# A change to a kernel

A Trainium2 kernel in Tile. Each change is traced through the code before it is run; then its result is given, and at the end why.

## The inputs

From the reference program:

~~~python
kernel_name = 'mk_gnn_resnorm_d1_gnn_r8_608c05'
~~~

The reference program's inputs, by name, type and shape:

~~~text
x: float32 [6250, 256]
src: int32 [200000]
dst: int32 [200000]
L0_gnn_W_gc: float32 [256, 256]
L0_gnn_b_gc: float32 [256]
L0_gnn_W_res: float32 [256, 256]
L0_gnn_b_res: float32 [256]
L0_gnn_Wg: float32 [256, 64]
L0_gnn_bg: float32 [64]
L0_gnn_w1: float32 [64, 256, 512]
L0_gnn_b1: float32 [64, 512]
L0_gnn_w2: float32 [64, 512, 256]
L0_gnn_b2: float32 [64, 256]
L0_gnn_gamma: float32 [256]
L0_gnn_beta: float32 [256]
~~~

## The kernel

This version passes the check below. Parts that the changes do not touch are left out, as marked.

~~~python
from contextlib import ExitStack
import concourse.bass as bass
import concourse.tile as tile
from concourse import mybir
from concourse.bass import ds
from concourse.masks import make_identity
from concourse._compat import with_exitstack
F32 = mybir.dt.float32
F32R = mybir.dt.float32r
BF16 = mybir.dt.bfloat16
FP16 = mybir.dt.float16
I32 = mybir.dt.int32
# ... lines 13 to 16 left out
PSUM = bass.MemoryType.PSUM
# ... lines 18 to 22 left out
N = 6250
TP = 125
NT = N // TP
D = 256
H = 512
E = 64
# ... lines 29 to 31 left out
NE = 200000
NGR = 1568
NGU = -(-NE // 128)
WIN = 128
# ... lines 36 to 57 left out
SYNCED = mybir.DependencyInfo(mybir.DependencyClass.Sync, mybir.DependencyReason.DATA)
def _node(g):
    return N * min(1.0, g * 128 / NE) ** 2
def _plan():
# ... lines 62 to 72 left out
    while 16.0 + 1.03 * (pe + (NGU - g) * 0.265) < (NGU - g) * 1.6:
        best = None
        for w in range(2, 11):
            for k in range(1, 12):
                n = 1
                while fits(g, k, w, n + 1):
# ... lines 79 to 84 left out
                if best is None or c / (n * k) < best[0]:
                    best = (c / (n * k), k, w, n)
        _, k, w, n = best
        dense.append((g, k, w, n))
# ... lines 89 to 91 left out
    while g < NGU:
        k = 1
        while g + k < NGU and span(g, k + 1) <= WIN:
            k += 1
        gather.append((g, k))
        g += k
    return dense, gather, pe
DENSE, GATHER, DENSE_PE = _plan()
GD = GATHER[0][0]
ND = len(DENSE)
WMAX = max(c[2] for c in DENSE)
NPM = -(-max(c[3] for c in DENSE) // 8) * 8
NC = ND + len(GATHER)
LG = -(-GD // 32) * 32
LANES = 36
APART = [c[1] * 128 * (N * max(_node(c[0]), 0.5)) ** 0.5 >= NE for c in DENSE]
# ... lines 108 to 112 left out
def gnn_moe_kernel(ctx, tc, x_in, src, dst, bases, nexts, firsts, parts, lasts, W_gc, b_gc, W_res, b_res, Wg, bg, w1, b1, w2, b2,
                   gamma, beta, out):
    nc = tc.nc
    V, S, G, T = nc.vector, nc.scalar, nc.gpsimd, nc.tensor
    def floor_div(o, v, by):
        V.tensor_scalar(o, v, 1.0 / by, 0.5 / by - 0.5, op0=ALU.mult, op1=ALU.add)
        V.tensor_scalar(o, o, MAGIC, MAGIC, op0=ALU.add, op1=ALU.subtract)
    def node_rows(ap, t0, n):
        return ap[t0 * TP:(t0 + n) * TP, :].rearrange("(t p) d -> p t d", p=TP)
    def node_dma(eng, to_sbuf, tile_ap, rows):
        for a, b in ((0, 112), (112, TP)):
            if to_sbuf:
                eng.dma_start(out=tile_ap[a:b], in_=rows[a:b])
            else:
                eng.dma_start(out=rows[a:b], in_=tile_ap[a:b])
    def bcast_rows(ap, n):
        return ap.rearrange("(o d) -> o d", o=1).to_broadcast([n, ap.shape[0]])
    def f32(ap):
        return ap.bitcast(F32)
    dram = ctx.enter_context(tc.tile_pool(name="dram", bufs=1, space=DRAM))
# ... lines 133 to 135 left out
    x_dram = dram.tile([N, D], F32, name="x_dram")
    mis_dram = dram.tile([128, NGR], F32, name="mis_dram")
    y_dram = dram.tile([2 * N + 128 * COLS, D], F32, name="y_dram")
    const = ctx.enter_context(tc.tile_pool(name="const", bufs=1))
# ... lines 140 to 145 left out
    for a in range(0, NT * WMAX, 128):
        b = min(a + 128, NT * WMAX)
        V.tensor_scalar(iota_h[:, a:b, :], iota_f[:, :b - a, None].to_broadcast([128, b - a, 2]), float(a), None,
                        op0=ALU.add)
    iota_2 = const.tile([128, 128, 2], BF16, name="iota_2")
    V.tensor_copy(iota_2, iota_f[:, :, None].to_broadcast([128, 128, 2]))
# ... lines 152 to 154 left out
    top = const.tile([TP, NT, 2], F32, name="top")
    topi = const.tile([TP, NT, 2], U32, name="topi")
    bsum = const.tile([TP, D], F32, name="bsum")
    wgate = const.tile([128, 2, E], F32, name="wgate")
    bgate = const.tile([TP, E], F32, name="bgate")
    with tc.tile_pool(name="edges", bufs=1) as ep, ExitStack() as later:
# ... lines 161 to 166 left out
        places = ep.tile([ND, NPM], I32, name="places")
# ... lines 168 to 174 left out
        for c, (g0, k, w, n) in enumerate(DENSE):
            a = g0
            while a < g0 + k * n:
# ... lines 178 to 180 left out
                cuts.append((a, b, w))
                a = b
        def pairs(t, c0, n, m):
            return t[:, c0:c0 + n].rearrange("p (c r) -> p c r", r=2)[:, :, None, :] \
                .to_broadcast([128, n // 2, m, 2])
        def hot_pairs(o, t, c0, n, m):
            V.tensor_tensor(o, pairs(t, c0, n, m),
                            iota_2[:, None, :m, :].to_broadcast([128, n // 2, m, 2]), ALU.is_equal)
# ... lines 189 to 194 left out
        with tc.tile_pool(name="late", bufs=1) as lp, tc.tile_pool(name="both", bufs=2) as bp, \
                tc.tile_pool(name="deg", bufs=1) as dp, tc.tile_pool(name="hot", bufs=2) as hp, \
# ... lines 197 to 215 left out
            G.dma_start(out=first, in_=firsts.to_broadcast([128, NC]))
            base = dp.tile([128, GD], F32, name="base")
            G.dma_start(out=base, in_=bases.to_broadcast([128, GD]))
            V.memset(key[:, GD - 1:], 0.0)
            part = dp.tile([128, 2, ND], F32, name="part")
            G.dma_start(out=part, in_=parts.rearrange("p (k c) -> p k c", k=2))
            G.dma_start(out=okc, in_=lasts.to_broadcast([128, ND]))
            G.dma_start(out=following[:, :GD], in_=nexts.to_broadcast([128, GD]))
            state = {}
            def load(t):
                if t < NT and t % 2 == 0:
                    state[t] = ld.tile([TP, 2, D], F32, name="f", bufs=3)
                    node_dma(nc.sync, True, state[t], node_rows(x_in, t, 2))
# ... lines 229 to 238 left out
            for c, (g0, k, w, n) in enumerate(DENSE):
                if c == ND - 1 or DENSE[c + 1][2] != w:
                    G.memset(wide[:, DENSE[a][0]:g0 + k * n], float(w - 1))
                    wides.append((DENSE[a][0], g0 + k * n, w))
                    S.activation(rows_w[:, 0, a:c + 1], ones[:, a:c + 1], AF.Copy, scale=float(w - 1))
                    a = c + 1
            for a, c in ((0, APART.index(True)), (APART.index(True), ND)):
                assert all(APART[c:]) or not any(APART[a:c])
                S.activation(rows_w[:, 2, a:c], ones[:, a:c], AF.Copy, scale=float(APART[a]))
            S.activation(rows_w[:, 1, :], rows_w[:, 0, :], AF.Copy, scale=-1.0, bias=float(WIN - 1))
# ... lines 249 to 257 left out
            for k, values in enumerate((LOW, HIGH)):
                c = 0
                while c < NC:
                    m = 1
                    while c + m < NC and values[c + m] == values[c]:
# ... lines 263 to 290 left out
            run = dp.tile([128, NC], F32, name="run")
            neg = dp.tile([128, NC], F32, name="neg")
            def windows():
                V.tensor_scalar(first, first, float(N), None, op0=ALU.min)
                V.tensor_tensor_scan(run, ones[:, :NC], first, 0.0, op0=ALU.mult, op1=ALU.max)
                V.tensor_copy(base_i, run[0:1, :])
                G.tensor_scalar(neg, run, -1.0, None, op0=ALU.mult)
                G.memset(shift, 0.0)
                G.tensor_tensor(shift[:, 1:ND], run[:, :ND - 1], run[:, 1:ND], ALU.subtract)
                G.tensor_tensor(shift[:, ND:NC], run[:, ND:NC], run[:, ND - 1:NC - 1], ALU.subtract)
                G.tensor_scalar(shift, shift, pidx, None, op0=ALU.add)
                V.tensor_tensor(pos, part[:, 0, :], first[:, :ND], ALU.subtract)
                G.tensor_tensor(okc, okc, first[:, :ND], ALU.subtract)
                G.tensor_tensor(okc, okc, rows_w[:, 0, :], ALU.add)
                G.tensor_tensor(part[:, 1, :], part[:, 1, :], part[:, 0, :], ALU.subtract)
            def off_parts():
                V.tensor_tensor(away[:, 0, :], part[:, 1, :], rows_w[:, 0, :], ALU.is_gt)
                V.tensor_tensor(away[:, 1, :], part[:, 1, :], rows_w[:, 2, :], ALU.is_lt)
                V.tensor_add(away[:, 0, :], away[:, 0, :], away[:, 1, :])
            def off_windows():
                V.tensor_scalar(away[:, 1, :], okc, float(WIN - 1), None, op0=ALU.is_gt)
                V.tensor_tensor(away[:, 2, :], run[:, :ND], first[:, :ND], ALU.is_gt)
            def off_limits():
                V.tensor_tensor(limits[:, 0, :], limits[:, 0, :], run[0:1, :], ALU.is_gt)
                V.tensor_tensor(limits[:, 1, :], limits[:, 1, :], run[0:1, :], ALU.is_lt)
                V.tensor_reduce(off_place, limits.rearrange("p k c -> p (k c)"), AX.X, ALU.max)
            def placed():
# ... lines 318 to 322 left out
                V.tensor_copy(places, pp[:, :NPM])
            CG = 32
            degp = ps_deg.tile([128, 2 * NT], F32, name="degp")
            def turned(t):
# ... lines 327 to 331 left out
                S.copy(state["fT", t], pt)
            def project(t):
# ... lines 334 to 339 left out
                S.copy(hx[:, t % 2, :], pr)
                if t % 2:
                    node_dma(nc.sync, False, hx[:, :, D:], node_rows(r_dram, t - 1, 2))
                    node_dma(nc.sync, True, f32(hrow[:, t - 1:t + 1, D:2 * D]), hx[:, :, :D])
            dstf = lp.tile([128, NGR], F32, name="dstf", tag="dst")
            mf = lp.tile([128, NGR], F32, name="mf", tag="b")
            masks = {
# ... lines 347 to 349 left out
                22: lambda: S.activation(kd, unfit, AF.Copy, accum_out=nmis[:, 0:1]),
                23: lambda: S.activation(mf[:, :GD], unfit, AF.Copy, scale=-4.0 * FAR, bias=4.0 * FAR),
                26: lambda: V.tensor_scalar(past, keyg, 0.0, None, op0=ALU.is_ge),
                29: lambda: V.scalar_tensor_tensor(fit, keyg, float(WIN), past, op0=ALU.is_lt, op1=ALU.mult),
                30: lambda: S.activation(past, fit, AF.Copy, accum_out=nmis[:, 1:2]),
                31: lambda: S.activation(mf[:, GD:], fit, AF.Copy, scale=FAR),
                33: lambda: G.dma_start(out=mis_dram, in_=mf),
            }
            off = [(S.activation, (keyg[:, g0 - GD:g0 - GD + k], dstf[:, g0:g0 + k], AF.Identity),
                    neg[:, ND + c:ND + c + 1]) for c, (g0, k) in enumerate(GATHER)]
            YR = 2 * N // 128
            def zero_rows(r, n):
                nc.sync.dma_start(out=y_dram[0:128 * YR, :].rearrange("(p r) d -> p r d", p=128)[:, r:r + n, :],
                                  in_=zeros[:, None, :D].to_broadcast([128, n, D]))
            turned(0)
            for i in range(NGR // CG):
# ... lines 366 to 370 left out
                if i == 2:
# ... lines 372 to 374 left out
                    for g, h, w in wides:
                        S.activation(wide[:, g:h], hi_b[:, g:h], AF.Copy, scale=0.5 * w)
                    G.dma_start(out=dstf, in_=dst)
                    windows()
                if i == 3:
                    nc.sync.dma_start(out=bsum, in_=bcast_rows(b_gc, TP))
                    nc.sync.dma_start(out=bres, in_=bcast_rows(b_res, TP))
                    nc.sync.dma_start(out=wgate, in_=Wg.rearrange("(k p) d -> p k d", p=128))
                    nc.sync.dma_start(out=bgate, in_=bcast_rows(bg, TP))
                if i == 8:
                    G.tensor_tensor(bsum, bsum, bres, ALU.add)
# ... lines 386 to 405 left out
                if i % 6 == 0 and 6 <= i <= 42:
                    r = i // 6 * 7
                    nc.scalar.dma_start(out=z_dram[0:6272, :].rearrange("(p r) d -> p r d", p=128)[:, r - 7:r, :],
                                        in_=zeros[:, None, :].to_broadcast([128, 7, D + 2]))
# ... lines 410 to 412 left out
                if i == 7:
                    S.activation(keyg[:, NGU - GD:], dstf[:, NGU:], AF.Copy)
                if i == NGR // CG - 1:
                    S.activation(kd[:, :1], ones[:, :1], AF.Sqrt)
# ... lines 417 to 423 left out
            S.activation(s_out, s_out, AF.Sqrt)
# ... lines 425 to 427 left out
            V.reciprocal(s_out, s_out)
# ... lines 429 to 437 left out
            T.transpose(pdm, dmax.to_broadcast([TP, 128]), ident[:TP, :TP])
# ... lines 439 to 444 left out
        with tc.tile_pool(name="xs", bufs=1) as xs, tc.tile_pool(name="hotg", bufs=2) as hg, \
                tc.tile_pool(name="res", bufs=1) as rsp, tc.tile_pool(name="rows", bufs=1) as rp, \
                tc.tile_pool(name="hotc", bufs=2) as hc, tc.tile_pool(name="cnt", bufs=1) as cp, \
                tc.tile_pool(name="ps_c", bufs=4, space=PSUM) as ps_c, \
                tc.tile_pool(name="ps_s", bufs=1, space=PSUM) as ps_s, \
                tc.tile_pool(name="ps_g", bufs=2, space=PSUM) as ps_g:
            counts = [cp.tile([128, NT, WIN], F32R, name=f"counts{i}") for i in range(2)]
            for i, t0, clear in [(0, t0, c) for t0, c in zip(range(0, NT - 10, 10), (V, G, V, G))] + \
                    [(1, t0, G) for t0 in range(0, NT, 10)]:
                clear.memset(f32(counts[i][:, t0:t0 + 10, :]), 0.0)
            NR = 8
            ring = []
            for i in range(NR):
                r = rp.tile([128, 2 * D + 2], F32R, name=f"r{i}")
                G.memset(f32(r[:, 2 * D:2 * D + 1]), 1.0)
                G.memset(f32(r[:, 2 * D + 1:]), 0.0)
                ring.append(r)
            def fetch(r, idx):
                G.indirect_dma_start(out=f32(r[:, :2 * D]), out_offset=None, in_=h_dram[:, :],
                                     in_offset=bass.IndirectOffsetOnAxis(ap=idx, axis=0))
            def add_rows(pg, r, hot, first, last):
                T.matmul(pg, hot, r[:, D:], start=first, stop=False)
                T.matmul(pg[:, :D], hot, r[:, :D], start=False, stop=last)
            def rows_of(col, name):
                to = rsp.tile([WIN, WIN], F32, name=name)
                V.tensor_scalar(to, iota_f, shift[:, col:col + 1], None, op0=ALU.is_equal)
                return to
            def sums_done(res, c):
                row = nc.values_load(base_i[0:1, c:c + 1], engines=(SP_E,), min_val=0, max_val=N,
# ... lines 474 to 480 stand in the diff
                    S.activation(hrow[:, u, :D], f32(hrow[:, u, D:2 * D]), AF.Copy, scale=s_out[:, u:u + 1])
                for u in (t - 1, t):
                    V.scalar_tensor_tensor(hrow[:, u, D:2 * D], f32(hrow[:, u, D:2 * D]), s_out[:, u:u + 1],
                                           f32(hrow[:, u, :D]), op0=ALU.mult, op1=ALU.subtract)
                if t % 5 == 4 or t % 10 == 5:
                    n = 6 if t % 10 == 5 else 4
                    node_dma(nc.sync, False, f32(hrow[:, t + 1 - n:t + 1, :2 * D]), node_rows(h_dram, t + 1 - n, n))
            def left_edges():
                V.tensor_sub(nmis[:, 0:1], nmis[:, 0:1], nmis[:, 1:2])
                V.tensor_add(nmis[:, 0:1], nmis[:, 0:1], held_by)
                V.tensor_sub(nmis[:, 0:1], nmis[:, 0:1], okd)
                pn = banks[1][0:1, :128]
                T.transpose(pn, nmis[:, 0:1], ident)
                spare = xs.tile([TP, 2], F32, name="s_in")
                nm, again = spare[0:1, 0:1], spare[0:1, 1:2]
                V.tensor_reduce(nm, pn, AX.X, ALU.max)
                V.tensor_scalar(again, nm, 1.0, off_place, op0=ALU.add, op1=ALU.max)
                V.tensor_scalar(again, again, 1.0, None, op0=ALU.min)
                V.tensor_copy(redo, again)
                V.tensor_scalar(nm, nm, 1.0, float(NGU), op0=ALU.add, op1=ALU.mult)
                V.tensor_scalar(nm, nm, float(NGU), None, op0=ALU.min)
                V.tensor_copy(some, nm)
            groups = [(c, j, i) for c, (g0, k, w, n) in enumerate(DENSE) for j in range(n) for i in range(k)]
            KB = 2
            hots, los = {}, {}
            def lo_of(q):
                if q * PAIRS < GD:
                    live["between"] = True
                    los[q] = hc.tile([128, PAIRS // 2, 128, 2], BF16, name="lo")
                    hot_pairs(los[q], lo_b, q * PAIRS, PAIRS, 128)
            def hot_of(q):
                if q >= len(cuts):
                    return
                live["between"] = True
                a, b, w = cuts[q]
                e, m = a - a % 2, NT * w
                n = b + b % 2 - e
                hot = hc.tile([128, n * m], BF16, name="hotk", bufs=KB, padded_shape=[128, NT * LANES])
                hot = hot.rearrange("p (c j r) -> p c j r", j=m, r=2)
                V.tensor_tensor(hot, pairs(key, e, n, m), iota_h[:, None, :m, :].to_broadcast([128, n // 2, m, 2]),
                                ALU.is_equal)
                for g in range(a, b):
                    hots[g] = hot[:, (g - e) // 2, :, (g - e) % 2]
            def count(g):
                c, j, i = groups[g]
                g0, k, w, n = DENSE[c]
                if i == 0:
                    live["pc"] = ps_c.tile([128, 512], F32, name="pc")
                r = g % PAIRS
                pc = live["pc"][:, :NT * w]
                T.matmul(pc, los[g // PAIRS][:, r // 2, :, r % 2], hots.pop(g), start=(i == 0),
                         stop=(i == k - 1))
                if g % PAIRS == 1:
                    lo_of(g // PAIRS + 1)
                if g == cuts[cut_of[g]][1] - 1:
                    hot_of(cut_of[g] + KB)
                if i == k - 1:
                    if j % 8 == 0:
# ... lines 539 to 560 stand in the diff
                    live["between"] = False
            def multiply(c, t):
                sm, by = banks[c % 2][:, :D + 2], counts[c % 2][:TP, t, :]
                T.matmul(sm, by, hrow[:, t, D:], start=(t == 0), stop=False)
                T.matmul(sm[:, :D], by, hrow[:, t, :D], start=False, stop=(t == NT - 1))
                if c and t == 9:
                    live["over"] = rows_of(c, "overd")
                if c and t == 25:
                    T.matmul(sm, live["over"], ends_met["dense"], start=False, stop=False)
                if t == NT - 1:
                    res = rsp.tile([WIN, D + 2], F32, name="resd")
                    S.activation(res, sm, AF.Copy, scale=okc[:, c:c + 1])
                    ends_met["dense"] = res
                    if c < ND - 1:
                        sums_done(res, c)
            def last_rows():
                pw, res = banks[(ND - 1) % 2][:, :D + 2], ends_met["dense"]
                T.matmul(pw, rows_of(ND, "overd"), ends_met["gather"], start=True, stop=True)
                V.tensor_tensor(res, pw, res, ALU.add)
                sums_done(res, ND - 1)
            made = {"below": 0, "above": NT, "gathered": len(GATHER)}
            def x_load(rows_z, rows_r, n):
                z = xs.tile([TP, 2, D + 2], F32, name="z")
                xr = xs.tile([TP, 2, D], F32, name="xr2")
                node_dma(nc.sync, True, z[:, :n, :], rows_z)
# ... lines 586 to 600 stand in the diff
                        T.transpose(bank[:, (2 * u + k) * TP:(2 * u + k + 1) * TP], xr[:, u, k * 128:(k + 1) * 128],
                                    ident[:TP, :TP])
                xT = xs.tile([128, 4 * TP], F32, name="xT", bufs=1)
                S.copy(xT[:, :2 * n * TP], bank[:, :2 * n * TP])
                return xT
            def x_logits(bank, xT, n):
                for u in range(n):
                    for k in range(2):
                        T.matmul(bank[:TP, u * E:(u + 1) * E], xT[:, (2 * u + k) * TP:(2 * u + k + 1) * TP],
# ... lines 610 to 624 stand in the diff
                    t0 = made["below"]
                    made["below"] += 2
                elif made["above"] - above >= 2:
                    made["above"] -= 2
                    t0 = made["above"]
                else:
                    return
                live["x"] = (t0, *x_load(node_rows(z_dram, t0, 2), node_rows(r_dram, t0, 2), 2))
            def x_step(c, t):
                bank = banks[(c + 1) % 2]
                twice = c >= ND - 2
# ... lines 636 to 653 stand in the diff
                    return n * (0.18 + k * (0.09 + 0.035 * w)) + 4.0
                lo_of(0)
                made_of = 1
                for q in range(KB):
                    hot_of(q)
                    halves(made_of)
                    made_of += 2
                S.activation(counts[0][:, NT - 10:, :], iota_f[:, None, :].to_broadcast([128, 10, WIN]), AF.Copy, scale=0.0)
                g, n = 0, DENSE[0][1] * DENSE[0][3]
                for g in range(n):
                    yield of_one_hots(0) / n, lambda g=g: count(g)
                    if g % 4 == 3:
                        yield 1.0, lambda t=made_of: halves(t)
                        made_of += 2
                for c in range(ND):
                    todo, us = {}, 0.0
                    if c < ND - 1:
                        g0, k, w, n = DENSE[c + 1]
                        us = max(0.021 + 0.0208 * w, (of_one_hots(c + 1) - 12.6) / (n * k),
                                 (n * (0.2 + w * 0.03) + 5.0 - 12.6) / (n * k))
                        for j in range(n):
                            todo.setdefault(1 + j * 42 // n, []).extend(range(g0 + j * k, g0 + j * k + k))
                    for t in range(NT):
                        for g in todo.get(t, []):
                            yield us, lambda g=g: count(g)
                        if c == 0 and t % 2 == 0 and made_of < NT:
                            yield 1.0, lambda t=made_of: halves(t)
# ... lines 681 to 693 left out
            def hot_rows(n):
                if n >= len(rows):
                    return
                live["between"] = True
# ... lines 698 to 700 left out
                V.tensor_tensor(hot[:, :m, :], keyg[:, g - GD:g - GD + m, None].to_broadcast([128, m, WIN]),
                                iota_f[:, None, :].to_broadcast([128, m, WIN]), ALU.is_equal)
                for u in range(m):
                    batch[n + u] = (hot[:, u, :], n + m if u == 0 else None)
            def gather(n):
                i, g = rows[n]
                g0, k = GATHER[i]
                if g == g0:
                    live["pg"] = ps_g.tile([WIN, D + 2], F32, name="pg")
                hot, further = batch.pop(n)
                if further is not None:
                    hot_rows(further)
                top = i == len(GATHER) - 1
                add_rows(live["pg"], ring[n % NR], hot, g == g0, top and g == g0 + k - 1)
                if n + NR < len(rows):
                    fetch(ring[n % NR], srcg[:, rows[n + NR][1] - GD:rows[n + NR][1] - GD + 1])
                if g == g0 and not top:
                    live["overg"] = rows_of(ND + i + 1, "overg")
                if g == g0 + k - 1:
                    if not top:
                        T.matmul(live["pg"], live["overg"], ends_met["gather"], start=False, stop=True)
                    res = rsp.tile([WIN, D + 2], F32, name="resg")
                    S.copy(res, live["pg"])
# ... lines 724 to 731 left out
            for us, run in work:
                run()
                now += us
                while n < len(rows) and now > LEAD + n * every:
# ... lines 736 to 743 left out
            ge = later.enter_context(tc.tile_pool(name="gen", bufs=1))
# ... lines 745 to 747 left out
            with tc.For_i(0, n_groups, 1) as gi:
                ends = ge.tile([128, 2], F32, name="ends")
                nc.sync.dma_start(out=ends[:, 0:1], in_=mis_dram[:, ds(gi, 1)])
                G.dma_start(out=ends[:, 1:2], in_=dst[:, ds(gi, 1)])
# ... lines 752 to 762 left out
                nc.sync.dma_start(out=sidx, in_=src[:, ds(gi, 1)])
                pe = ps_c.tile([128, 2, 128], F32, name="pe", tag="pc", padded_shape=[128, 2, 256])
                for k in range(2):
                    T.transpose(pe[:, k, :], ends[:, k:k + 1].to_broadcast([128, 128]), ident)
                low = ge.tile([128, 2], F32, name="low")
                V.tensor_reduce(low[:, 0:1], pe[:, 0, :], AX.X, ALU.min)
                V.tensor_reduce(low[:, 1:2], pe[:, 1, :], AX.X, ALU.max)
                num = ge.tile([128, 1], F32, name="num")
                V.tensor_sub(num, low[:, 1:2], low[:, 0:1])
                V.tensor_scalar(num, num, float(WIN), 0.0, op0=ALU.add, op1=ALU.max)
                floor_div(num, num, WIN)
                numi = ge.tile([1, 1], I32, name="numi")
                V.tensor_copy(numi, num[0:1, :])
                start = ge.tile([128, 1], F32, name="start")
                V.tensor_copy(start, low[:, 0:1])
                n_win = nc.values_load(numi, min_val=0, max_val=N // WIN + 1,
                                       skip_runtime_bounds_check_because="counted from the node numbers")
                with tc.For_i(0, n_win, 1):
                    at = ge.tile([128, 1], F32, name="at")
                    V.tensor_sub(at, ends[:, 0:1], start)
                    zi = ge.tile([128, 1], I32, name="zi")
                    V.tensor_scalar(zi, pidx, start, None, op0=ALU.add)
                    pg = ps_g.tile([WIN, D + 2], F32, name="pg")
                    fetch(ring[0], sidx)
                    hot = hg.tile([128, WIN], F32R, name="hot_e", tag="hot", padded_shape=[128, HB * WIN])
                    V.tensor_scalar(hot, iota_f, at, None, op0=ALU.is_equal)
                    add_rows(pg, ring[0], hot, True, True)
                    res = rsp.tile([WIN, D + 2], F32, name="res_e", tag="resg")
                    S.copy(res, pg)
                    add_to_nodes(res, zi)
                    V.tensor_scalar(start, start, float(WIN), None, op0=ALU.add)
            with tc.For_i(0, NT, 1) as ti:
# ... lines 795 to 805 stand in the diff
            left_over = (made["below"], made["above"])
    ones = ctx.enter_context(tc.tile_pool(name="onepool", bufs=1)).tile([128, 128], F32, name="ones")
    V.memset(ones, 1.0)
    b1T = ctx.enter_context(tc.tile_pool(name="b1pool", bufs=1)).tile([128, 4, E], F32, name="b1T")
    xpool = ctx.enter_context(tc.tile_pool(name="xpool", bufs=1))
    x = xpool.tile([TP, NT, D], F32, name="x")
    rpool = ctx.enter_context(tc.tile_pool(name="route", bufs=1))
    ids = rpool.tile([128, COLS], I32, name="ids")
    dest = rpool.tile([128, COLS], I32, name="dest")
    gates = rpool.tile([TP, 2, NT], F32, name="gates")
    c0 = rpool.tile([TP, D], F32, name="c0")
    order = rpool.tile([1, E], I32, name="order")
    nleft = rpool.tile([1, 1], I32, name="nleft")
    tile_b = rpool.tile([TP, NT], BF16, name="tile_b")
    digit = rpool.tile([TP, 2], F32, name="digit")
    past = rpool.tile([TP, 2, NT], F32, name="past")
    blk = rpool.tile([TP, 2, NT], F32, name="blk")
    inb = rpool.tile([TP, 2, NT], BF16, name="inb")
    valid = rpool.tile([TP, 2, NT], F32, name="valid")
    first_of = rpool.tile([TP, E], F32, name="first_of")
    dump8 = rpool.tile([128, FULL], F32, name="dump8")
    rtp = tc.tile_pool(name="rt", bufs=1)
    rt = rtp.__enter__()
    ones_b = rt.tile([128, 128], BF16, name="ones_b")
    G.memset(ones_b, 1.0)
    upto_b = rt.tile([128, 128], BF16, name="upto_b")
# ... lines 832 to 837 left out
    for g, n in zip(going, (NA, NB)):
        S.activation(g, iota_f[:TP, None, :n].to_broadcast([TP, E, n]), AF.Copy, scale=0.0, bias=1.0)
        S.activation(g[:, :, 0:1], iota_f[:TP, :E, None], AF.Copy, scale=0.0)
# ... lines 841 to 856 left out
    G.tensor_copy(number, pidx[:E].to_broadcast([E, 128]))
# ... lines 858 to 863 left out
    with tc.tile_pool(name="xw", bufs=1) as xw, tc.tile_pool(name="xl", bufs=3) as xl, \
            tc.tile_pool(name="xt", bufs=4) as xt, \
# ... lines 866 to 871 left out
        both = [rt.tile([TP, E, n], BF16, name=f"both{k}") for k, n in enumerate((NA, NB))]
        incl = [rt.tile([TP, E, n], BF16, name=f"incl{k}") for k, n in enumerate((NA, NB))]
        def picked(a, b, o):
            V.tensor_copy(ex[:, :, o:o + b - a], topi[:, a:b, 0:2].rearrange("p t j -> p j t"))
        def chosen(k):
# ... lines 877 to 879 left out
            for j in range(2):
                V.tensor_tensor(pick[k][j].rearrange("p e (c r) -> p e c r", r=2),
                                exb[:, j, o:o + n].rearrange("p (c r) -> p c r", r=2)[:, None, :, :].to_broadcast(shape),
                                iota_2[:TP, :E, None, :].to_broadcast(shape), ALU.is_equal)
# ... lines 884 to 887 left out
        def turn(t):
# ... lines 889 to 891 left out
            turned[t] = xt.tile([128, 2, TP], F32, name="xT")
            S.copy(turned[t], pt)
# ... lines 894 to 900 left out
        with tc.manual_schedule():
            sums = {}
            for t0 in range(ta, tb, 2):
                n = min(2, tb - t0)
                z = xl.tile([TP, 2, D + 2], F32, name="z")
                node_dma(nc.sync, True, z[:, :n, :], node_rows(z_dram, t0, n))
                node_dma(nc.sync, True, x[:, t0:t0 + n, :], node_rows(r_dram, t0, n))
# ... lines 908 to 912 left out
            for t0, z in sums.items():
                n = min(2, tb - t0)
                V.tensor_tensor(x[:, t0:t0 + n, :], x[:, t0:t0 + n, :], bsum[:, None, :].to_broadcast([TP, n, D]),
                                ALU.add)
                s_in = xl.tile([TP, 2], F32, name="s_in")
                V.tensor_scalar_max(s_in[:, :n], z[:, :n, D], 1.0)
                S.activation(s_in[:, :n], s_in[:, :n], AF.Sqrt)
                V.reciprocal(s_in[:, :n], s_in[:, :n])
                for t in range(t0, t0 + n):
                    V.scalar_tensor_tensor(x[:, t, :], z[:, t - t0, :D], s_in[:, t - t0:t - t0 + 1], x[:, t, :],
# ... lines 923 to 929 left out
            logit = xt.tile([TP, tb - ta, E], F32, name="logit")
            V.tensor_tensor(logit, turned["pl"], bgate[:, None, :].to_broadcast([TP, tb - ta, E]), ALU.add)
            best = xt.tile([TP, tb - ta, 8], F32, name="best")
            besti = xt.tile([TP, tb - ta, 8], U32, name="besti")
            for t in range(ta, tb):
                V.max(out=best[:, t - ta, :], in_=logit[:, t - ta, :])
                V.max_index(out=besti[:, t - ta, :], in_max=best[:, t - ta, :], in_values=logit[:, t - ta, :])
            V.tensor_copy(top[:, ta:tb, :], best[:, :, :2])
            V.tensor_copy(topi[:, ta:tb, :], besti[:, :, :2])
            for t in range(ta, tb):
                T.matmul(p0, ones[:TP, :TP], x[:, t, :], start=(t == ta), stop=(t == tb - 1))
            S.activation(c0, p0, AF.Copy, scale=1.0 / ((tb - ta) * TP))
            node_dma(nc.sync, False, x[:, ta:tb, :], node_rows(x_dram, ta, tb - ta))
            for a, b in ((0, ta), (tb, NT)):
                for t0 in range(a, b, 10):
                    n = min(10, b - t0)
                    node_dma(nc.sync, True, x[:, t0:t0 + n, :], node_rows(x_dram, t0, n))
        for k in range(4):
            pb = ps_x.tile([128, E], F32, name="pb", tag="pl")
            T.transpose(pb, b1row[:, k * 128:(k + 1) * 128], ident[:E, :E])
            S.copy(b1T[:, k, :], pb)
# ... lines 951 to 956 left out
    def in_order(ins):
        if not as_written:
            tc.keep_in_program_order(ins)
    def first_weights(at):
        er = nc.values_load(at, engines=(SP_E, DVE_E), min_val=0, max_val=E - 1,
                            skip_runtime_bounds_check_because="an expert")
        w1s = wp.tile([128, 2, H], F32, name="w1s")
        in_order(nc.sync.dma_start(out=w1s, in_=w1v[ds(er, 1)].rearrange("o p k h -> (o p) k h")))
        b1c = gx.tile([128, 4], F32, name="b1c", bufs=4)
        V.tensor_copy(b1c, b1T[:, :, ds(er, 1)].rearrange("p c o -> p (c o)"))
        return w1s, b1c
    def second_weights(at):
        er = nc.values_load(at, engines=(SP_E,), min_val=0, max_val=E - 1,
# ... lines 970 to 972 left out
        in_order(nc.sync.dma_start(out=w2s, in_=w2v[ds(er, 1)].rearrange("o p k d -> (o p) k d")))
        in_order(nc.sync.dma_start(out=b2s, in_=b2[ds(er, 1), :].to_broadcast([128, D])))
# ... lines 975 to 979 left out
    V.tensor_sub(g2, top[:, :, 1], top[:, :, 0])
    S.activation(g2, g2, AF.Exp)
    g1 = rt.tile([TP, NT], F32, name="g1")
    V.tensor_scalar(g1, g2, 1.0, None, op0=ALU.add)
    V.reciprocal(g1, g1)
# ... lines 985 to 988 left out
    with tc.tile_pool(name="ps_r", bufs=1, space=PSUM) as ps_r, tc.manual_schedule(engines={PE_E}):
# ... lines 990 to 992 left out
        def ranks(k, e0, n):
# ... lines 994 to 997 left out
            if k:
                T.matmul(rk, ones_b[:TP, :TP], incl[0][:, e0:e0 + n, NA - 1:].to_broadcast([TP, n, m]), start=False,
# ... lines 1000 to 1017 left out
        T.transpose(cps[:, 1, :], first_b.to_broadcast([E, 128]), ident[:E, :E])
# ... lines 1019 to 1025 left out
        for a in parts:
            rk, k, e0, n, m = early.pop(0) if early else ranks(*a)
            T.matmul(rk, step_b, place_b[:, e0:e0 + n, None].to_broadcast([1, n, m]), start=False, stop=True)
# ... lines 1029 to 1031 left out
        while n > 2:
# ... lines 1033 to 1043 left out
    for k, r in enumerate(turns[:3]):
        firsts_of.append(first_weights(order[0:1, r:r + 1]))
        if k < 2:
            seconds_of.append(second_weights(order[0:1, r:r + 1]))
# ... lines 1048 to 1054 left out
        V.scalar_tensor_tensor(lack, past, float(c), lack if k else blk, op0=ALU.is_ge, op1=ALU.add)
    col = rt.tile([TP, 2, NT], F32, name="col")
    V.scalar_tensor_tensor(col, past, 1.0, blk, op0=ALU.add, op1=ALU.add)
    V.scalar_tensor_tensor(col, lack, float(MOST), col, op0=ALU.is_lt, op1=ALU.mult)
    blk_b = rt.tile([TP, 2, NT], BF16, name="blk_b")
    V.tensor_scalar(blk_b, col, -1.0, None, op0=ALU.add)
    V.tensor_scalar(valid, rank, float(CAP), None, op0=ALU.is_lt)
    TB = 10
    def table(pool, id_t, id_p, blk_b, n):
        for t0 in range(0, NT, TB):
            for j in range(2):
                shape = [TP, TB // 2, 128, 2]
                q = pool.tile(shape, BF16, name="q")
                V.tensor_tensor(q, inb[:, j, t0:t0 + TB].rearrange("p (c r) -> p c r", r=2)[:, :, None, :]
                                .to_broadcast(shape), iota_2[:TP, None, :, :].to_broadcast(shape), ALU.is_equal)
                q_p = pool.tile(shape, BF16, name="q_p")
                S.activation(q_p, q, AF.Copy, scale=digit[:, j:j + 1])
                q_t = pool.tile(shape, BF16, name="q_t")
                V.tensor_tensor(q_t, q, tile_b[:, t0:t0 + TB].rearrange("p (c r) -> p c r", r=2)[:, :, None, :]
                                .to_broadcast(shape), ALU.mult)
                shape = [TP, TB // 2, n, 2]
                cols = pool.tile(shape, BF16, name="cols")
                V.tensor_tensor(cols, blk_b[:, j, t0:t0 + TB].rearrange("p (c r) -> p c r", r=2)[:, :, None, :]
                                .to_broadcast(shape), iota_2[:TP, None, :n, :].to_broadcast(shape), ALU.is_equal)
# ... lines 1079 to 1083 left out
    def tokens(pool, id_t, id_p, dump, n, ids, dest):
        idp = pool.tile([128, n], F32, name="idp")
        S.copy(idp, id_p)
# ... lines 1087 to 1091 left out
        V.scalar_tensor_tensor(idp, idf, 0.0, dump, op0=ALU.is_equal, op1=ALU.mult)
# ... lines 1093 to 1112 left out
    with tc.tile_pool(name="ex", bufs=2) as xp, \
# ... lines 1114 to 1117 left out
        def free_of_last(w):
            written.append(w)
            n = len(written)
            last = n == COLS
            if n > AHEAD and not last:
                for u in written[-AHEAD:-1]:
                    tc.declare_no_dep(w, u, reason="different rows of y_dram")
                tc.add_manual_dep(w, written[-AHEAD - 1].name, SYNCED, reason="the fourth write before")
            if last:
                for u in written[-AHEAD - 1:-1]:
                    tc.add_manual_dep(w, u.name, SYNCED, reason="all writes before")
# ... lines 1129 to 1133 left out
        def rows_in(idc, m, static=True):
            xgs = []
            for k, at in enumerate(idc):
                n = min(128, m - k * 128)
                xg = gx.tile([128, D], F32, name="xg")
                kept(static)(out=xg[:n], out_offset=None, in_=x_dram[:, :],
                             in_offset=bass.IndirectOffsetOnAxis(ap=at[:n], axis=0))
                xgs.append(xg)
# ... lines 1142 to 1151 left out
        def first_layer(w1s, b1_e, xgT, m):
            hT = xp.tile([128, 4, FIRST], F32, name="hT")
            def piece(c):
# ... lines 1155 to 1158 left out
                S.activation(hT[:, c, :m], ph[:, :m], AF.Gelu, bias=b1_e[:, c:c + 1])
            return hT, [lambda c=c: piece(c) for c in range(4)]
        def second_layer(w2s, b2s, hT, to, m, static):
            def block(k):
                n = min(128, m - k * 128)
                py = ps_y.tile([128, D], F32, name="py")
# ... lines 1165 to 1169 left out
                w = kept(k == 0 and static)(out=y_dram[:, :],
                                         out_offset=bass.IndirectOffsetOnAxis(ap=to[k][:n], axis=0),
                                         in_=ys[:n], in_offset=None)
                if static:
                    free_of_last(w.ins)
            return [lambda k=k: block(k) for k in range(len(to))]
        def expert(at, idc, to, m):
            w1s, b1_e = first_weights(at)
            w2s, b2s = second_weights(at)
            hT, pieces = first_layer(w1s, b1_e, turned_in(rows_in(idc, m, False), m), m)
            for run in pieces + second_layer(w2s, b2s, hT, to, m, False):
                run()
        def columns(tab, e):
# ... lines 1183 to 1185 left out
        def slotted():
            rows = [rows_in(columns(ids, e), slots_of_turn[e]) for e in range(EARLY)]
            xgTs = [turned_in(rows[0], slots_of_turn[0])]
            hTs = []
            for e in range(-1, E):
                if e >= 0:
                    ahead(e)
                if 0 <= e < E - EARLY:
                    rows.append(rows_in(columns(ids, e + EARLY), slots_of_turn[e + EARLY]))
                first, second = [], []
                if e + 1 < E:
                    hT, first = first_layer(*firsts_of[e + 1], xgTs[e + 1], slots_of_turn[e + 1])
                    hTs.append(hT)
                if e >= 0:
                    second = second_layer(*seconds_of[e], hTs[e], columns(dest, e), slots_of_turn[e], True)
                for run in first[:2]:
                    run()
                if e + 2 < E:
                    xgTs.append(turned_in(rows[e + 2], slots_of_turn[e + 2]))
                if e % 4 == 0 and e < NT:
                    xs = x[:, e:min(e + 4, NT), :]
                    V.tensor_tensor(xs, xs, c0[:, None, :].to_broadcast([TP, min(4, NT - e), D]), ALU.subtract)
                for k in range(4):
                    for run in second[k:k + 1] + first[2 + k:3 + k]:
                        run()
                if e % 4 == 1 and e > 4 and e // 4 * 4 - 4 < NT:
                    t0 = e // 4 * 4 - 4
                    n = min(4, NT - t0)
                    G.tensor_tensor(fb[:, t0:t0 + n, :], fb[:, t0:t0 + n, :],
                                    bet[:, None, :].to_broadcast([TP, n, D]), ALU.add)
        def ahead(e):
            if e % 4 == 2:
                t0 = e // 4 * 4
                n = min(4, NT - t0)
                if n > 0:
                    for a, b in ((0, 112), (112, TP)):
                        nc.sync.dma_start(out=fb[a:b, t0:t0 + n, :], in_=node_rows(x_in, t0, n)[a:b])
            if e + 2 < E:
                seconds_of.append(second_weights(order[0:1, turns[e + 2]:turns[e + 2] + 1]))
            if e + 3 < E:
                firsts_of.append(first_weights(order[0:1, turns[e + 3]:turns[e + 3] + 1]))
        with tc.manual_schedule(engines={PE_E, ACT_E, DVE_E, SP_E}):
            as_written.append(True)
# ... lines 1229 to 1232 left out
        with tc.For_i(0, n_left, 1), tc.tile_pool(name="all", bufs=1) as ap:
            with tc.For_i(0, E, 1) as r:
                mine = ap.tile([TP, 2, NT], F32, name="mine")
                V.tensor_scalar(mine, past, first_of[:, ds(r, 1)], None, op0=ALU.is_equal)
# ... lines 1237 to 1246 left out
                with tc.For_i(0, FULL, 1) as i:
                    idc = xp.tile([128, 1], I32, name="idc")
                    V.tensor_copy(idc, ids8[:, ds(i, 1)])
                    to = xp.tile([128, 1], I32, name="toc")
                    V.tensor_copy(to, dest8[:, ds(i, 1)])
                    expert(order[0:1, ds(r, 1)], [idc], [to], 128)
    y_rows = y_dram[0:2 * N, :].rearrange("(n j) d -> n (j d)", j=2)
    with tc.tile_pool(name="fin", bufs=1) as fp, tc.tile_pool(name="gat", bufs=8) as gp, \
# ... lines 1255 to 1258 left out
        S.activation(eps[:, 1:2], eps[:, 0:1], AF.Sqrt)
        pm = ps_m.tile([TP, D], F32, name="pm")
        pv = ps_m.tile([TP, D], F32, name="pv")
        for t0 in range(0, NT, 2):
            yr = gp.tile([TP, 2, 2, D], F32, name="yr")
            node_dma(nc.sync, True, yr.rearrange("p t j d -> p t (j d)"), node_rows(y_rows, t0, 2))
# ... lines 1265 to 1269 left out
            S.activation(sq, x[:, t0:t0 + 2, :], AF.Square)
# ... lines 1271 to 1280 left out
        V.tensor_scalar(scale, scale, 0.0, BN_EPS, op0=ALU.max, op1=ALU.add)
        S.activation(scale, scale, AF.Sqrt)
        V.reciprocal(scale, scale)
# ... lines 1284 to 1286 left out
        part = {}
        groups, t0 = [], 0
        for n in [1, 2, 3] + [5] * ((NT - 10) // 5) + [3, 1]:
            groups.append((t0, n))
            t0 += n
        assert t0 == NT
        def scaled(t0, n):
            xs, fs = x[:, t0:t0 + n, :], fb[:, t0:t0 + n, :]
            V.tensor_tensor(xs, xs, scale[:, None, :].to_broadcast([TP, n, D]), ALU.mult)
            V.tensor_tensor(fs, fs, less[:, None, :].to_broadcast([TP, n, D]), ALU.subtract)
        def sums(t0, n):
# ... lines 1298 to 1302 left out
            part[t0] = lm
        def squares(t0, n):
            ssq = fl.tile([TP, 5], F32, name="ssq", bufs=3)
            for t in range(n):
                sq = fl.tile([TP, D], F32, name="sq2")
                S.activation(sq, x[:, t0 + t, :], AF.Square, bias=part[t0][:, t:t + 1],
                             accum_out=ssq[:, t:t + 1])
            S.activation(ssq[:, :n], ssq[:, :n], AF.Sqrt, scale=1.0 / D, bias=eps[:, 0:1])
            part["ssq", t0] = ssq
        def rows_out(t0, n):
            rs, lm = part.pop(("ssq", t0)), part.pop(t0)
            V.reciprocal(rs[:, :n], rs[:, :n])
            V.tensor_mul(lm[:, :n], lm[:, :n], rs[:, :n])
            o = fl.tile([TP, 5, D], F32, name="o")
            for t in range(n):
                S.activation(o[:, t, :], x[:, t0 + t, :], AF.Identity, scale=rs[:, t:t + 1], bias=lm[:, t:t + 1])
            node_dma(nc.sync, False, o[:, :n, :], node_rows(out, t0, n))
        for i, g in enumerate(groups):
            scaled(*g)
# ... lines 1322 to 1328 left out
def kernel(**inputs):
# ... lines 1330 to 1336 left out
    def put(name, a):
        arrays[f"in_{name}_dram"] = a
        args.append(nc.dram_tensor(f"in_{name}_dram", a.shape, _mybir.dt.from_np(a.dtype), kind="ExternalInput").ap())
    for name in _INS:
# ... lines 1341 to 1345 left out
        put(name, a)
        if name == "dst":
# ... lines 1348 to 1353 left out
            put("bases", b)
            put("nexts", s)
            put("firsts", _np.ascontiguousarray(a[0:1, [c[0] for c in DENSE + GATHER]]))
# ... lines 1357 to 1362 left out
            put("parts", b)
            put("lasts", _np.ascontiguousarray(a[0:1, [c[0] + (c[3] - 1) * c[1] for c in DENSE]]))
# ... lines 1365 to 1369 left out
~~~

## The check

Each version is built for the chip and then run in the instruction-level simulator with its race detector on. The run must end, and the outputs must be finite and agree with the reference within bounds. A version can fail by a data race, a semaphore race, a deadlock, NaN or inf, wrong values, a read of memory that it has not written, or a refusal by the build. The simulator fills memory that was never written with NaN and refuses most reads of bytes that still belong to an earlier tile. Tile gives a tile its slot at its first write; tiles of one tag take their slots in the order in which the code first writes them, while other ready work may be reordered; a deadlock over slots is found when the kernel is built.

## Change 1, to the kernel above

~~~diff
--- before.py
+++ after.py
@@ -474,7 +474,7 @@
                                      skip_runtime_bounds_check_because="at most N")
                 nc.sync.dma_start(out=z_dram[ds(row, WIN), :], in_=res)
             ends_met = {}
-            live = {"between": False}
+            live = {"between": False, "carry": []}
             banks = [ps_s.tile([128, 512], F32, name=f"sm{i}") for i in range(2)]
             def halves(t):
                 for u in (t - 1, t):
@@ -539,22 +539,27 @@
                         _, live["at"] = nc.values_load_multi_w_load_instructions(
                             places[c:c + 1, j:j + 8], engines=(ACT_E, DVE_E), min_val=0, max_val=WIN - w,
                             skip_runtime_bounds_check_because="clipped to what the window leaves")
-                    carried()
+                    carried(1)
                     at, pc = live["at"][j % 8], pc.rearrange("p (t w) -> p t w", w=w)
                     if j == 0:
-                        live["adds"] = []
-                        S.copy(counts[c % 2][:, :, :w], pc)
+                        live["adds"], live["carry"] = [], []
+                        live["puts"] = [S.copy(counts[c % 2][:, :, :w], pc).ins]
                     else:
                         put = S.copy(counts[c % 2][:, :, 1:][:, :, ds(at, w - 1)], pc[:, :, 1:])
                         for a in live["adds"]:
                             tc.declare_no_dep(put.ins, a, reason="other columns of the window")
-                        live["carry"] = (counts[c % 2][:, :, ds(at, 1)], pc[:, :, 0:1], APART[c])
+                        live["carry"].append((counts[c % 2][:, :, ds(at, 1)], pc[:, :, 0:1], APART[c]))
+                        live["puts"].append(put.ins)
                     if j == n - 1:
-                        carried()
-            def carried():
-                if "carry" in live:
-                    to, more, apart = live.pop("carry")
+                        carried(0)
+            def carried(but):
+                while len(live["carry"]) > but:
+                    to, more, apart = live["carry"].pop(0)
                     add = V.tensor_tensor(to, more, f32(to), ALU.add).ins
+                    j = len(live["adds"])
+                    tc.add_manual_dep(add, live["puts"][j + 1].name, SYNCED, reason="its bank, and the column of the part in front")
+                    for a in live["puts"][j + 2:]:
+                        tc.declare_no_dep(add, a, reason="columns behind it")
                     for a in live["adds"][:None if live["between"] else -1] if apart else ():
                         tc.declare_no_dep(add, a, reason="another column of the window")
                     live["adds"].append(add)
@@ -586,15 +591,19 @@
                 node_dma(nc.sync, True, xr[:, :n, :], rows_r)
                 return z, xr
             def x_make(z, xr, n, rows_x):
-                V.tensor_tensor(xr[:, :n, :], xr[:, :n, :], bsum[:, None, :].to_broadcast([TP, n, D]), ALU.add)
                 s_in = xs.tile([TP, 2], F32, name="s_in")
-                V.tensor_scalar_max(s_in[:, :n], z[:, :n, D], 1.0)
-                S.activation(s_in[:, :n], s_in[:, :n], AF.Sqrt)
-                V.reciprocal(s_in[:, :n], s_in[:, :n])
-                for u in range(n):
+                def roots():
+                    V.tensor_scalar_max(s_in[:, :n], z[:, :n, D], 1.0)
+                    S.activation(s_in[:, :n], s_in[:, :n], AF.Sqrt)
+                def biased():
+                    V.tensor_tensor(xr[:, :n, :], xr[:, :n, :], bsum[:, None, :].to_broadcast([TP, n, D]), ALU.add)
+                    V.reciprocal(s_in[:, :n], s_in[:, :n])
+                def scaled(u):
                     V.scalar_tensor_tensor(xr[:, u, :], z[:, u, :D], s_in[:, u:u + 1], xr[:, u, :],
                                            op0=ALU.mult, op1=ALU.add)
-                node_dma(nc.sync, False, xr[:, :n, :], rows_x)
+                    if u == n - 1:
+                        node_dma(nc.sync, False, xr[:, :n, :], rows_x)
+                return [roots, biased] + [lambda u=u: scaled(u) for u in range(n)]
             def x_turn(bank, xr, n):
                 for u in range(n):
                     for k in range(2):
@@ -610,15 +619,21 @@
                                  wgate[:, k, :], start=(k == 0), stop=(k == 1))
             def x_top(bank, n, to, toi):
                 logit = xs.tile([TP, 2, E], F32, name="logit", bufs=1)
-                V.tensor_tensor(logit[:, :n, :], bank[:TP, :n * E].rearrange("p (t e) -> p t e", t=n),
-                                bgate[:, None, :].to_broadcast([TP, n, E]), ALU.add)
                 best = xs.tile([TP, 2, 8], F32, name="best")
                 besti = xs.tile([TP, 2, 8], U32, name="besti")
-                for u in range(n):
-                    V.max(out=best[:, u, :], in_=logit[:, u, :])
-                    V.max_index(out=besti[:, u, :], in_max=best[:, u, :], in_values=logit[:, u, :])
-                V.tensor_copy(to, best[:, :n, :2])
-                V.tensor_copy(toi, besti[:, :n, :2])
+                def biased():
+                    V.tensor_tensor(logit[:, :n, :], bank[:TP, :n * E].rearrange("p (t e) -> p t e", t=n),
+                                    bgate[:, None, :].to_broadcast([TP, n, E]), ALU.add)
+                def largest():
+                    for u in range(n):
+                        V.max(out=best[:, u, :], in_=logit[:, u, :])
+                def places():
+                    for u in range(n):
+                        V.max_index(out=besti[:, u, :], in_max=best[:, u, :], in_values=logit[:, u, :])
+                def copied():
+                    V.tensor_copy(to, best[:, :n, :2])
+                    V.tensor_copy(toi, besti[:, :n, :2])
+                return [biased, largest, places, copied]
             def x_next(c):
                 below, above = BELOW[c], ABOVE[made["gathered"]] if made["gathered"] < len(GATHER) else NT
                 if below - made["below"] >= 2:
@@ -636,18 +651,22 @@
                 u = (t - 10) % 18 if twice else t - 10
                 if u == 0 and "x" in live:
                     t0, z, xr = live["x"]
-                    x_make(z, xr, 2, node_rows(x_dram, t0, 2))
+                    live["steps"] = x_make(z, xr, 2, node_rows(x_dram, t0, 2))
+                if u in (0, 2, 4, 6) and live.get("steps"):
+                    live["steps"].pop(0)()
                 if u == 10:
                     now = live.pop("x", None)
                     if now:
                         live["xT"] = (now[0], x_turn(bank, now[2], 2))
                     if c and (c, t) != (ND - 1, 38):
                         x_next(c)
-                if u == (14 if twice else 22) and "xT" in live:
+                if u == (13 if twice else 22) and "xT" in live:
                     x_logits(bank, live["xT"][1], 2)
-                if u == (17 if twice else 27) and "xT" in live:
+                if u == (14 if twice else 26) and "xT" in live:
                     t0 = live.pop("xT")[0]
-                    x_top(bank, 2, top[:, t0:t0 + 2, :], topi[:, t0:t0 + 2, :])
+                    live["steps"] = x_top(bank, 2, top[:, t0:t0 + 2, :], topi[:, t0:t0 + 2, :])
+                if u in ((14, 15, 16, 17) if twice else (26, 28, 30, 32)) and live.get("steps"):
+                    live["steps"].pop(0)()
             def dense():
                 def of_one_hots(c):
                     g0, k, w, n = DENSE[c]
@@ -795,11 +814,13 @@
                 def rows_at(ap):
                     return ap[0:N, :].rearrange("(t p) d -> t p d", p=TP)[ds(ti, 1)].rearrange("t p d -> p t d")
                 z, xr = x_load(rows_at(z_dram), rows_at(r_dram), 1)
-                x_make(z, xr, 1, rows_at(x_dram))
+                for run in x_make(z, xr, 1, rows_at(x_dram)):
+                    run()
                 x_logits(banks[1], x_turn(banks[0], xr, 1), 1)
                 most = ge.tile([TP, 1, 2], F32, name="most")
                 mosti = ge.tile([TP, 1, 2], U32, name="mosti")
-                x_top(banks[1], 1, most, mosti)
+                for run in x_top(banks[1], 1, most, mosti):
+                    run()
                 V.tensor_copy(top[:, ds(ti, 1), :], most)
                 V.tensor_copy(topi[:, ds(ti, 1), :], mosti)
             later.close()
~~~

### Trace

1. The hunks, in order.
- Hunk 1: `live` gains `"carry": []`; Python state only.
- Hunk 2, in `count` and `carried`: carries become a list and are emitted one part later through `carried(1)`. Each add gets a Sync edge to `puts[j + 1]` and loses its edges to `puts[j + 2:]`. It touches `counts[c % 2]`, the PSUM tag `pc` (`ps_c`, bufs=4), ScalarE and VectorE.
- Hunk 3: `x_make` returns four closures; tag `s_in` of `xs` (bufs=1), `xr`, `z`, `x_dram`.
- Hunk 4: `x_top` returns four closures; tags `logit`, `best`, `besti`, and `bank`.
- Hunk 5: `x_step` spreads the closures over u; `x_logits` moves to 13 or 22, `x_top` to 14 or 26.
- Hunk 6: the `For_i` over `ti` runs the closures in a row.

2. Emission order in hunk 2, at the last group of each part J.
- J=0: `carried(1)` finds an empty list; `adds` and `carry` are reset; put0 is written.
- J=1: the list is empty; put1; carry = [c1].
- J=2: length 1 is not above 1; put2; carry = [c1, c2].
- J=3: add(c1) is emitted, then put3; carry = [c2, c3].
- J=n-1: add(c(n-3)), put(n-1), then `carried(0)` emits add(c(n-2)) and add(c(n-1)).
Every carry is added once and the list is empty at the next window. For n=1 nothing is added.

3. Indices. In add(c1), `j = len(live["adds"])` is 0, so `puts[1]` is put1, the copy out of the same `pc`. In general add(cm) names `puts[m]`, which exists, since it was appended beside cm. `puts[j + 2:]` is put(m+1) in the steady state, and empty for the very last add. The inner `j` is local to `carried` and does not disturb the `j` of `count`.

4. Does add(cm) collide with a copy in PSUM? The Trainium skill, "PSUM — Partial Sum Buffer", states that ScalarE and VectorE on one bank and quadrant collide even when both only read. add(cm) reads `pc[:, :, 0:1]` of part m and put m reads `pc[:, :, 1:]` of the same tile. The line `tc.add_manual_dep(add, live["puts"][j + 1].name, SYNCED, ...)` makes the add wait for that copy. put(m+1) reads a different `pc` tile of [128, 512] f32, 2048 bytes, a whole other bank. The bank is guarded.

5. Do four `pc` slots still suffice? When add(c1) is emitted, parts 1, 2 and 3 are live: three tiles. Part 4 takes the slot of part 0, released by put0. Part 5 takes the slot of part 1, and add(c1) was emitted at the end of part 3, ahead of the first matmul of part 5. In general part J needs add(c(J-4)), emitted at J-2. At a window's end all carries are emitted. No slot waits on a later instruction.

6. Does add(cm) overlap put(m+1) in `counts`? add(cm) reads and writes column at_m. put(m+1) writes `[:, :, 1:][:, :, ds(at, w - 1)]`, the columns at_(m+1)+1 to at_(m+1)+w-1. They are disjoint whenever at_m <= at_(m+1). The printed declaration on `put` against all earlier adds, "other columns of the window", asserts the same fact about the same pairs: before the change add(cm) came first and put(m+1) was declared free of it. The new line frees the same pair in the opposite emission order. The lines that compute `places` are left out. The set of unordered add and put pairs has not grown.

7. Is add(cm) still behind the earlier copies whose columns may contain at_m? put(m-1) writes up to at_(m-1)+w-1 and can cover at_m. Only `puts[j + 2:]` is declared free; put0 to put(m-1) remain tracked writers of `counts[c % 2]` ahead of the add. The add also waits for the completion of put m, which stands later on ScalarE, and the same PSUM page calls the ScalarE queue strict FIFO. So the column holds its copied value, or the cleared or earlier one, before the add reads it.

8. The add-to-add rule reads `live["between"]`, set by `lo_of`, `hot_of`, `hot_rows` and cleared after an add. With `carried(0)` two adds now stand side by side. The second finds `between` False, so the slice is `[:-1]` and the previous add keeps its edge. When windows are not `APART`, no edge is dropped. Adjacent adds on VectorE remain ordered.

9. Registers. `live["at"]` is reloaded at `j % 8 == 0`. The access pattern of cm is built at part m with its own `at`. At J=8 the new load precedes add(c6), and add(c7) follows at J=9. Before the change the load at J=8 already preceded add(c7), so values of two loads were live together; the stretch grows by one part, with two old values in place of one. The count of registers rises by at most one value per engine.

10. Hunk 5, `twice` false, u = t-10. u=0 builds the steps and runs `roots`; 2 runs `biased`; 4 and 6 run `scaled(0)` and `scaled(1)` with the store. `x_turn` at u=10 reads the finished `xr`. `x_next` at u=10 loads the next `z` and `xr` after their last readers. `x_logits` at 22; `x_top` steps at 26, 28, 30, 32, which is t=36 to 42, below 49. All eight closures run.

11. `twice` true, u = (t-10) % 18. t=0..9 gives u=8..17, t=10..27 and t=28..45 give 0..17, t=46..49 give 0..3. In t=0..9, u=10 at t=2 pops and turns x, and logits and top follow at t=5 to 9. The tail matters: t=46 is u=0 and t=48 is u=2.
- c=ND-2: `x_next` ran at t=38, so t=46 runs `roots` and t=48 `biased`. Two steps, `scaled(0)` and `scaled(1)`, remain.
- c=ND-1 begins at t=0 with u=8. No u in (0, 2, 4, 6) comes before u=10 at t=2.
This holds only if `x_step` is called for t=46..49 or t=0..9; its call site is left out. The passing code narrows it: there `(c, t) != (ND - 1, 38)` suppresses the load after the last round, so rounds are t=10..27 and 28..45. Had t=46 been called for c=ND-2, the passing code would make x at t=46 and turn it at t=2, and the final window would then load at t=2, 20 and 38, equally consistent. The printed lines do not decide it. With t=46 and 48 called, `x_turn` would read an unscaled `xr`, the store to `x_dram` would never be written, and `x_top` at u=14 would overwrite the steps.

12. `biased` of `x_top` reads `banks[(c + 1) % 2]` at t=42 or earlier; the next `multiply` on it starts at t=0 of c+1, tracked by Tile. In `x_make`, `s_in` is first written by `roots` and last read at u=6; `left_edges` uses the tag too, and its call site is left out. Each of `best` and `besti` is written before `copied`. Hunk 6 keeps the order roots, biased, scaled, then `x_turn`. No operand, shape or space changes.

13. Weighing. Hunk 2 closes on printed lines; its riskiest access is add(cm) beside put(m+1), closed by the column order of step 6. The open point is step 11, which fails only under an unseen call range. `t - 10` in both branches and rounds of 18 over t=10..45 suggest two whole rounds per window. The forecast is a pass, with unwritten `x_dram` rows as the chief risk and a race on `counts` second.

Verdict before the run: it passes the check (chance of passing: 57 in 100).

### Result

The version passed the check.

## Why change 1 passed

A near version failed with a data race:

~~~text
PsumBankConflict: PSUM bank conflict (core 0): DVE READ(pc_3139) and the earlier Activation READ(pc_3139) both use PSUM bank 2, partitions 0-31, and nothing orders them: the earlier instruction is Activation instruction #214 and engine DVE is only synchronized with Activation instructions through #213.
Prior Instruction I-3143 : ACT TensorCopy wait:S[Activation_49]>=200 out=[dt.float32r@counts0_2888_set:R[Activation_tmp_30193][[6400, 128], [128, 50]]] in=[dt.float32@pc_3139_set+1:[[512, 128], [2, 50]]]  update:S[Activation_49]++1
[cut]
~~~

From that version to this one:

~~~diff
--- before.py
+++ after.py
@@ -558,6 +558,6 @@
                     add = V.tensor_tensor(to, more, f32(to), ALU.add).ins
                     j = len(live["adds"])
-                    tc.add_manual_dep(add, live["puts"][j].name, SYNCED, reason="the column of the part in front")
-                    for a in live["puts"][j + 1:]:
+                    tc.add_manual_dep(add, live["puts"][j + 1].name, SYNCED, reason="its bank, and the column of the part in front")
+                    for a in live["puts"][j + 2:]:
                         tc.declare_no_dep(add, a, reason="columns behind it")
                     for a in live["adds"][:None if live["between"] else -1] if apart else ():
~~~

The weak place is the delayed add in `carried`. The add for part m reads `pc[:, :, 0:1]` on VectorE, and the copy `put` of part m reads `pc[:, :, 1:]` of the same tile on ScalarE. The rule comes from the Trainium skill, "PSUM — Partial Sum Buffer": two engines on one bank and quadrant collide, reads against reads included, even at disjoint columns. The message agrees.

At that add, `j = len(live["adds"])` is m-1, so `puts[j + 1]` is the copy out of the same `pc`. The Sync edge names it, and `puts[j + 2:]` frees only the later copy, which reads another `pc` tile.

The near version waited on `puts[j]`, one copy too early, and its `puts[j + 1:]` declared the add free of its own part's copy. I-3143 is such a copy: it reads `pc_3139_set+1` with step 2 over 50 elements (w=2) into `counts0` at a register offset. DVE was synchronized through #213 and the copy is #214. The DVE reader is cut from the message; the add in `carried` is the only VectorE read of a tile named `pc` in the printed code.

In the kernel before the change no add was declared free of a copy emitted ahead of it, so Tile's same-bank tracking ordered the pair. Not run on the chip.

The trace in hindsight. The forecast was right. Step 4 decided it, on the index count of step 3.

Step 11 is false in "would then load at t=2, 20 and 38": `(c, t) != (ND - 1, 38)` suppresses the last, leaving t=2 and 20. It also missed that "equally consistent" is weak: were `x_step` called at t=2 of c=ND-2, the old code would turn an x loaded at t=20 of c=ND-3 that `x_make` never handled.

The pass settles that doubt for the simulator: no steps were dropped. Steps 6, 11 and 12 rested on left-out lines (`places`, the call sites of `x_step` and `left_edges`); the reading of the call range in step 13 was a guess. So "Hunk 2 closes on printed lines" in step 13 is too strong, since the column order of step 6 needs the left-out `places`. Step 1 is false in "`x_make` returns four closures" for n=1, the call of hunk 6, where it returns three.

To carry over. When a change delays a PSUM reader and frees it with `tc.declare_no_dep` over a slice of a list of instructions, run the indices by hand. Check that the slice excludes the other engine's reader of the same PSUM tile and that the Sync edge names that reader.
